# A change to a kernel

A Trainium2 kernel in raw Bass. Each change is traced through the code before it is run; then its result is given, and at the end why.

## The inputs

From the reference program:

~~~python
kernel_name = 'mk_metaformer_d1_conv_nchw256_r2_a0c168'
~~~

The reference program's inputs, by name, type and shape:

~~~text
x: float32 [64, 128, 32, 32]
L0_conv_loss: float32 []
L0_conv_w1: float32 [128, 128, 3, 3]
L0_conv_w2: float32 [128, 128, 1, 1]
L0_conv_b11: float32 [128]
L0_conv_b12: float32 [128]
L0_conv_b13: float32 [128]
L0_conv_b21: float32 [128]
L0_conv_b22: float32 [128]
L0_conv_b23: float32 [128]
L0_conv_a1: float32 [128]
L0_conv_a2: float32 [128]
L0_conv_g1m: float32 [128]
L0_conv_be1m: float32 [128]
L0_conv_m1m: float32 [128]
L0_conv_v1m: float32 [128]
L0_conv_g2m: float32 [128]
L0_conv_be2m: float32 [128]
L0_conv_m2m: float32 [128]
L0_conv_v2m: float32 [128]
L0_ffn_W_gat: float32 [128, 16]
L0_ffn_att_src: float32 [4, 4]
L0_ffn_att_dst: float32 [4, 4]
L0_ffn_b_gat: float32 [16]
L0_ffn_ln_gamma: float32 [16]
L0_ffn_ln_beta: float32 [16]
L0_ffn_W1: float32 [4, 128, 256]
L0_ffn_b1: float32 [4, 256]
L0_ffn_W2: float32 [4, 256, 128]
L0_ffn_b2: float32 [4, 128]
L0_ffn_edge_index: int32 [2, 524288]
~~~

## The kernel

This version passes the check below. Parts that the changes do not touch are left out, as marked.

~~~python
from contextlib import ExitStack, contextmanager
import concourse.bass as bass
from concourse import mybir
F32 = mybir.dt.float32
I32 = mybir.dt.int32
I16 = mybir.dt.int16
U16 = mybir.dt.uint16
BF16 = mybir.dt.bfloat16
ALU = mybir.AluOpType
ACT = mybir.ActivationFunctionType
AX = mybir.AxisListType
P = 128
EDGES = 524288
HALF = 32768
HEADS, EXPERTS = 4, 4
EDGE_COLS = EDGES // P
# ... lines 17 to 19 left out
SHIFT = HALF // 2 - LEAST
FLIP = 2 * SHIFT
ENTRIES = EDGES + HALF
RUN = ENTRIES // P
TAIL = RUN
CHUNKS = 68
COLS = RUN // CHUNKS
ROW = 24
BIG = 1e30
HIS = HALF // P
QUARTERS = 4
QCOLS = RUN // QUARTERS
WIDTH = RUN + P
SHIFT_BITS = 13
# ... lines 34 to 36 left out
TOK = 512
BLKS = TOK // P
TOKEN_TILES = HALF // TOK
# ... lines 40 to 43 left out
def rounds(eng, first, last, tail, unroll, body):
# ... lines 45 to 48 left out
        for at in range(first, first + unroll):
# ... lines 50 to 53 left out
def semaphores(nc, prefix, names):
    with ExitStack() as stack:
        signals = {n: stack.enter_context(nc.semaphore(f"{prefix}_{n}")) for n in names.split()}
        yield signals
        with nc.Block() as block:
            @block.gpsimd
            def _(pool):
                for s in signals.values():
                    pool.sem_clear(s)
def mixer(nc, io, tables):
    x, w1, w2 = io["x"], io["w1"], io["w2"]
    IMAGES, C, H, W = x.shape
# ... lines 66 to 71 left out
    LAST = IMAGES + 5
    FIRST, TAIL_ROUNDS = 8, 7
    x_d = x.rearrange("b c h w -> b c (h w)")
    xmid_d, norm_d, rows_d, agg = tables["xmid"], tables["norm"], tables["rows"], tables["agg"]
    with ExitStack() as ctx:
        def sb(name, shape, dt=F32): return ctx.enter_context(nc.sbuf_tensor(f"m_{name}", shape, dt))
        def ps(name, shape, dt=F32): return ctx.enter_context(nc.psum_tensor(f"m_{name}", shape, dt))
# ... lines 79 to 101 left out
        S = ctx.enter_context(semaphores(nc, "m", "par w params const ident dp sdv wsg wT x0 x1 x2 x3 x4 x5 xT1 st1 bn1 sd1 rc1 rs1 xt1 xnT1 xn sg1 conv z1 neg1 out1 sg2 "
             "conv2 z2 neg2 out2 xm xT2 st2 bn2 sd2 rc2 rs2 xt2 xnT2 tn rows rw stx0 stx1 stt0 stt1 str0 str1 xs hold still"))
        block = ctx.enter_context(nc.Block())
        def there(k, lag):
# ... lines 106 to 141 left out
        def _(pool):
# ... lines 143 to 148 left out
            for m in (identb, ident):
                last = pool.affine_select(out=m[:, :], in_=m[:, :], compare_op=ALU.not_equal, fill=1.0, base=0,
                                          pattern=[[-1, P]], channel_multiplier=1)
# ... lines 152 to 228 left out
            def go(i):
                n[0] += 1
                i.then_inc(S["dp"], 1)
                v.wait_ge(S["dp"], n[0])
# ... lines 233 to 369 left out
class Weights:
    def __init__(self, nc, ctx, io):
        def sb(n, shape): return ctx.enter_context(nc.sbuf_tensor(f"w_{n}", shape, F32))
        self.nc, self.io = nc, io
        self.w1 = sb("w1", [P, EXPERTS, HID * P]); self.w2 = sb("w2", [P, EXPERTS, HID, P]); self.b1 = sb("b1", [P, EXPERTS, HID]); self.b2 = sb("b2", [P, EXPERTS])
# ... lines 375 to 382 left out
class Outputs:
    STEPS, GAPS, AHEAD = EXPERTS * HID, EXPERTS * HID, 3
    def __init__(self, nc, ctx, weights, norm_d, kept_d, tiles):
        def ps(n, shape): return ctx.enter_context(nc.psum_tensor(f"o_{n}", shape, F32))
        self.nc, self.weights, self.norm_d, self.kept_d, self.TILES = nc, weights, norm_d, kept_d, tiles
        self.ROUNDS = tiles + 1
        self.S = ctx.enter_context(semaphores(nc, "o", "w ld0 ld1 ld2 ld3 hid gel y kept st0 st1"))
        self.hid_ps = ps("hid_ps", [P, 2, TOK]); self.y_ps = ps("y_ps", [P, 2, TOK])
# ... lines 391 to 394 left out
    def start_gpsimd(self, pool):
        pass
# ... lines 397 to 403 left out
        def sb(n, shape): return ctx.enter_context(self.nc.sbuf_tensor(f"o_{n}", shape, F32))
# ... lines 405 to 411 left out
        S = self.S
# ... lines 413 to 421 left out
    def vector(self, v, r, u):
        for _ in range(self.GAPS):
            u()
# ... lines 425 to 431 left out
        S, last = self.S, self.STEPS * self.TILES
# ... lines 433 to 453 left out
        S, last = self.S, self.STEPS * self.TILES
# ... lines 455 to 464 left out
class Pace:
    def __init__(self, parts, units, gaps):
        self.parts, self.units, self.gaps, self.passed, self.given = parts, units, gaps, 0, 0
# ... lines 468 to 472 left out
def sort_keys(nc, edges_d, keys_d, half, flag, other):
    PAIRS, CELL, RING = 4, 512, 4
    CHUNK = 2 * PAIRS
    CROSS = 2 * PART_BITS + 2
    with ExitStack() as ctx:
        def sb(name, shape, dt=F32): return ctx.enter_context(nc.sbuf_tensor(f"s{half}_{name}", shape, dt))
        ping = sb("ping", [P, EDGE_COLS]); pong = sb("pong", [P, EDGE_COLS]); upper = sb("upper", [P, EDGE_COLS])
        hi_half = sb("hi_half", [P, EDGE_COLS // 2])
        lane = sb("lane", [P, 8], I32); sign = sb("sign", [P, 8]); turn_sign = sb("turn_sign", [P, 8])
        ident = sb("ident", [P, P]); pad = sb("pad", [P, TAIL // P]); top = sb("top", [P, 1]); topf = sb("topf", [1, 1])
        u_a = sb("u_a", [P, HEAD_COLS]); u_b = sb("u_b", [P, HEAD_COLS])
        turned_ps = ctx.enter_context(nc.psum_tensor(f"s{half}_turned", [P, RING, CELL], F32))
        loaded, const, ident_ok, done, to_turn, turned, copied, tables, spent, stored, u_back, flagged, iota = (
# ... lines 486 to 490 left out
        def halves(ap, span, mirrored=False):
            v = ap.rearrange("p (g two h) -> p g two h", two=2, h=span)
            return v[:, :, 0, :], (v[:, :, 1, ::-1] if mirrored else v[:, :, 1, :])
        with ExitStack() as first:
            src, dst, word = (first.enter_context(nc.sbuf_tensor(f"s{half}_{n}", [P, EDGE_COLS], I32)) for n in ("src", "dst", "word"))
# ... lines 496 to 498 left out
            def _(sp):
                sp.dma_start(src[:, :], edge_rows[0]).then_inc(loaded, 16)
                sp.dma_start(dst[:, :], edge_rows[1]).then_inc(loaded, 16)
                if other: other.start_sync(sp)
                sp.wait_ge(const, 1)
                sp.dma_start(keys_d[0:1].rearrange("(a b) -> a b", a=1), pad[0:1, 0:1]).then_inc(stored, 16)
                sp.dma_start(keys_d[1 + EDGES + HALF:1 + EDGES + HALF + TAIL].rearrange("(a b) -> a b", a=P), pad[:, :]).then_inc(stored, 16)
                sp.wait_ge(stored, 32)
            @block.gpsimd
            def _(pool):
# ... lines 509 to 512 left out
                pool.affine_select(out=ident[:, :], in_=ident[:, :], compare_op=ALU.not_equal, fill=1.0, base=0,
                                   pattern=[[-1, P]], channel_multiplier=1).then_inc(ident_ok, 1)
# ... lines 515 to 518 left out
            def _(pe):
                if other: other.start_tensor(pe)
                if flag is not None:
                    pe.wait_ge(ident_ok, 1)
                    pe.wait_ge(flagged, 1)
                    pe.transpose(turned_ps[0:1, 0, 0:P], top[:, :], ident[:, :]).then_inc(flagged, 1)
            @block.scalar
            def _(act):
                if other: other.start_scalar(act)
            @block.vector
            def _(v):
                def go(i):
                    count[0] += 1
                    i.then_inc(done, 1)
                def settle():
                    v.wait_ge(done, count[0])
                edge_clamp, edge_op = ([float(HALF - SHIFT - 1)], ALU.min) if half == 0 else ([-float(SHIFT)], ALU.max)
                def words(word_f):
                    base = HALF * half + SHIFT
# ... lines 538 to 588 left out
        def target_of(b, x, c):
            if x % 2 == 0:
                return halves(b[:, c*CELL:(c+1)*CELL], spans[x])
            n, far = CELL // 2, EDGE_COLS // 2
# ... lines 593 to 623 left out
        block = ctx.enter_context(nc.Block())
# ... lines 625 to 642 left out
            def go(i):
                count[0] += 1
                i.then_inc(done, 1)
            def settle():
                v.wait_ge(done, count[0])
# ... lines 648 to 773 left out
        def _(pe):
# ... lines 775 to 800 left out
            for x in range(2):
# ... lines 802 to 804 left out
                for g in range(HEAD_COLS // P):
                    last = pe.transpose(turned_ps[:, 0, g*P:(g+1)*P], source[:, g*P:(g+1)*P], ident[:, :])
                last.then_inc(turned, 1)
class Places:
    def __init__(self, nc, ctx, half):
        def sb(name, shape, dt=F32): return ctx.enter_context(nc.sbuf_tensor(f"p{half}_{name}", shape, dt))
        self.index = sb("index", [P, RUN], U16); self.start = sb("start", [P, RUN], BF16)
# ... lines 812 to 868 stand in the diff
                def go(i):
                    n[0] += 1
                    i.then_inc(S["dv"], 1)
                def settle():
                    v.wait_ge(S["dv"], n[0])
                for q in range(QUARTERS):
                    cols = slice(q * QCOLS, (q + 1) * QCOLS)
                    v.wait_ge(S["key%d" % q], 16)
# ... lines 877 to 883 left out
                    go(v.tensor_tensor(kept.index[:, cols], mag[:, 1:QCOLS+1].bitcast(U16)[:, ::2], dfull[:, 1:QCOLS+1].bitcast(U16)[:, ::2], ALU.bitwise_xor))
                    go(v.tensor_tensor(kept.start[:, cols], seg[:, 1:QCOLS+1], seg[:, 0:QCOLS], ALU.not_equal))
                    if q == 0:
                        go(v.tensor_copy(kept.prev_seg[:, :], seg[:, 0:1]))
                        go(v.tensor_copy(kept.first_seg[:, :], seg[:, 1:2]))
                        go(v.tensor_scalar(kept.first[:, :], dfull[:, 1:2], 65535, None, ALU.bitwise_and))
# ... lines 890 to 937 stand in the diff
        def sb(name, shape, dt=F32): return during.enter_context(nc.sbuf_tensor(f"e{half}_{name}", shape, dt))
        def ps(name, shape, dt=F32): return during.enter_context(nc.psum_tensor(f"e{half}_{name}", shape, dt))
        zlast = keep("zlast", [P, ROW])
        x = make_experts(during) if make_experts else None
        index = sb("index", [P, 2, COLS], I32); one = sb("one", [P, 1])
# ... lines 943 to 952 stand in the diff
        LAST, TAIL_TURNS = CHUNKS + 1, 7
        def gathers_in(k): return not isinstance(k, int) or k < CHUNKS
        def attends(k): return not isinstance(k, int) or k >= 1
        res_rows = res_d.rearrange("(q f) r -> q (f r)", f=RUN)
        def gathered(eng, at, turn):
            eng.wait_ge(S["gat%d" % (at % 4)], 16 * COLS * (at // 4 + 1) + 16 * COLS * turn)
        with nc.Block() as block:
            @block.sync
            def _(sp):
                if x: x.start_sync(sp)
                def body(k, at, turn):
                    if attends(k):
                        q = (at - 1) % 2
                        need(sp, S["out"], k)
                        need(sp, S["top"], k)
                        sp.dma_start(res_rows[:, bass.ds((k - 1) * (COLS * ROW), COLS * ROW)],
                                     out[:, q, :, :].rearrange("p f r -> p (f r)")).then_inc(S["st%d" % q], 16)
                    if x: x.sync(sp, k, at, turn)
                rounds(sp, 6, LAST, TAIL_TURNS, 4, body)
                for q in range(2):
                    sp.wait_ge(S["st%d" % q], 16 * CHUNKS // 2)
                if x: x.end_sync(sp)
            @block.gpsimd
            def _(pool):
# ... lines 977 to 982 stand in the diff
                        need(pool, S["out"], k - 1)
                        pool.sem_inc(S["free"], 1)
                        for c in range(COLS):
                            pool.indirect_dma_start(got[:, at % 2, c, :], None, rows_d,
                                bass.IndirectOffsetOnAxis(ap=index[:, at % 2, c:c+1], axis=0)).then_inc(S["gat%d" % (at % 4)], 16)
# ... lines 988 to 995 stand in the diff
                    act.activation(index[:, at % 2, :], keys.index[:, bass.ds(k * COLS, COLS)], ACT.Copy).then_inc(S["idx"], 1)
                for k in range(2):
                    indices(k, k)
                act.wait_ge(S["const"], 1)
                def body(k, at, turn):
                    if attends(k):
# ... lines 1002 to 1011 left out
                    if attends(k):
# ... lines 1013 to 1015 left out
                        act.activation(kept[:, :, :], dif[:, 0, :, :], ACT.Exp).then_inc(S["exp"], 1)
                        act.activation(mx[:, at % 2, :, 0], mx[:, (at - 1) % 2, :, COLS], ACT.Copy)
                        act.activation(out[:, (at - 1) % 2, :, 20:24].rearrange("p c h -> p h c"), mx[:, (at - 1) % 2, :, 1:COLS+1], ACT.Copy).then_inc(S["top"], 1)
                    if x: x.scalar(act, k, at, turn)
                rounds(act, 6, LAST, TAIL_TURNS, 4, body)
            @block.vector
            def _(v):
# ... lines 1023 to 1028 stand in the diff
                        i = [0]
                        def go(ins):
                            i[0] += 1
                            ins.then_inc(S["proc"], 1)
                        def settle():
                            v.wait_ge(S["proc"], PROC * j + i[0])
                        if isinstance(k, int) and k == 1:
                            v.wait_ge(S["head"], 16)
                            v.tensor_copy(ad[:, 1, :, COLS-1], head0[:, 20:24]).then_inc(S["init"], 1)
                            v.memset(mx[:, 1, :, COLS], -BIG).then_inc(S["init"], 1)
# ... lines 1039 to 1061 left out
                        v.sem_inc(S["dif"], 1)
# ... lines 1063 to 1069 left out
                        for h in range(HEADS):
                            for w in range(EXPERTS):
                                ch = h * EXPERTS + w
                                go(v.tensor_tensor_scan(out[:, q, :, ch], kept[:, h, :], wgt[:, h, w, :], out[:, 1 - q, COLS-1, ch:ch+1], ALU.mult, ALU.add))
                        settle()
                        v.sem_inc(S["out"], 1)
                        assert i[0] == PROC, i[0]
# ... lines 1077 to 1082 stand in the diff
        during.close()
        gather_tokens(nc, ctx, keys, res_d, agg, half, gathers, zlast, finish)
def gather_tokens(nc, ctx, keys, res_d, agg, half, gathers, zlast, finish):
    def sb(name, shape, dt=F32): return ctx.enter_context(nc.sbuf_tensor(f"e{half}_{name}", shape, dt))
    def ps(name, shape, dt=F32): return ctx.enter_context(nc.psum_tensor(f"e{half}_{name}", shape, dt))
    def sem(name): return ctx.enter_context(nc.semaphore(f"g{half}_{name}"))
    CH = HEADS * (EXPERTS + 1)
    prev_seg, first_seg, last_seg, iota_f, pos, pos_i = keys.prev_seg, keys.first_seg, keys.last_seg, keys.iota_f, keys.pos, keys.pos_i
    ident = sb("g_ident", [P, P])
# ... lines 1092 to 1100 left out
    PER = 8
    tidx = sb("g_tidx", [P, 2, PER], I32); trow = sb("g_trow", [P, 2, PER, ROW]); tsum = sb("g_tsum", [P, 2, PER, HEADS]); trec = sb("g_trec", [P, 2, PER, HEADS])
    b_ps = ps("g_b_ps", [P, 512]); c_ps = ps("g_c_ps", [P, 512])
    S = dict(ctx.enter_context(semaphores(nc, f"g{half}", "const c2 dv pe act got idx agg dn free")))
    S.update({n: gathers(f"g{half}_{n}") for n in ("put", "tg0", "tg1")})
    TURNS = HIS // PER
    with nc.Block() as block:
        dv, pe_s = S["dv"], S["pe"]
        @block.gpsimd
        def _(pool):
            pool.memset(ident[:, :], 0.0).then_inc(S["const"], 1)
            pool.wait_ge(S["const"], 1)
            pool.iota(lane_i[:, :], [[0, 1]], base=RUN - 1, channel_multiplier=RUN)
            pool.affine_select(out=ident[:, :], in_=ident[:, :], compare_op=ALU.not_equal, fill=1.0, base=0, pattern=[[-1, P]], channel_multiplier=1).then_inc(S["const"], 1)
            pool.wait_ge(S["got"], 1)
            pool.indirect_dma_start(row[:, :], None, res_d, bass.IndirectOffsetOnAxis(ap=at_i[:, :], axis=0)).then_inc(S["put"], 16)
            pool.wait_ge(S["got"], 2)
            pool.indirect_dma_start(res_d, bass.IndirectOffsetOnAxis(ap=to_i[:, :], axis=0), new[:, :], None,
                                    bounds_check=ENTRIES - 1, oob_is_err=False).then_inc(S["put"], 16)
            pool.wait_ge(S["put"], 32)
            def body(k, at, turn):
                if not isinstance(k, int) or k < TURNS:
                    need(pool, S["idx"], k + 1)
                    need(pool, S["agg"], k - 1)
                    pool.sem_inc(S["free"], 1)
                    for c in range(PER):
                        pool.indirect_dma_start(trow[:, at % 2, c, :], None, res_d,
                            bass.IndirectOffsetOnAxis(ap=tidx[:, at % 2, c:c+1], axis=0)).then_inc(S["tg%d" % (at % 2)], 16)
# ... lines 1129 to 1131 left out
        def _(pe):
            pe.wait_ge(S["const"], 2)
            pe.wait_ge(S["c2"], 1)
            pe.transpose(b_ps[:, 0:P], one_lo[:, :], ident[:, :]).then_inc(pe_s, 1)
            pe.wait_ge(S["c2"], 2)
            pe.matmul(b_ps[:, P:P+HIS], one_lo_t[:, :], pos[:, :], start=True, stop=True).then_inc(pe_s, 1)
# ... lines 1138 to 1143 left out
            pe.transpose(c_ps[:, 448:448+CH], ss[:, 0:P], ident[0:CH, 0:CH]).then_inc(pe_s, 1)
        @block.scalar
        def _(act):
            act.wait_ge(S["act"], 1)
            act.activation(ee[:, :, :], dd[:, :, :], ACT.Exp).then_inc(S["act"], 1)
            act.wait_ge(S["act"], 3)
            act.activation(e2[:, :, :], d2[:, :, :], ACT.Exp).then_inc(S["act"], 1)
# ... lines 1151 to 1153 left out
            def go(i):
                n[0] += 1
                i.then_inc(dv, 1)
                v.wait_ge(dv, n[0])
# ... lines 1158 to 1241 left out
class Gates:
    NAMES = "con dv moments eps"
    def __init__(self, nc, ctx, io, S, name, width, split):
        self.split = split
        self.STEPS = 20 + 4 * (EXPERTS - 1) + (2 * PARTS - 1 + PARTS - 1 if split else 1)
        def sb(n, shape, dt=F32): return ctx.enter_context(nc.sbuf_tensor(f"{name}_{n}", shape, dt))
        D = HEADS * EXPERTS
        self.D, self.width, self.S, self.io = D, width, S, io
# ... lines 1250 to 1264 left out
    def vector(self, v, g, agg, result):
        dv, m, width, D = self.S["dv"], self.S["moments"], self.width, self.D
        cen, sq, mu, var, sd, rs, top = (t[:, :] if len(t.shape) == 2 else t[:, :, :] for t in (self.cen, self.sq, self.mu, self.var, self.sd, self.rs, self.top))
        sc, won, beats, ex, gate = self.sc, self.won, self.beats, self.ex, self.g
# ... lines 1269 to 1271 left out
        def go(i):
            n[0] += 1
            i.then_inc(dv, 1)
            v.wait_ge(dv, self.STEPS * g + n[0])
        v.wait_ge(self.S["con"], 48)
        go(v.tensor_tensor(cen, agg, row(0), ALU.add))
        go(v.reduce_sum(mu, cen, axis=AX.X))
# ... lines 1279 to 1281 left out
        go(v.reduce_sum(var, sq, axis=AX.X))
# ... lines 1283 to 1316 left out
class Upper:
    WEIGHINGS, FIRST = 4, 4
    def __init__(self, nc, ctx, io, weights, norm_d, mid_d, out_d, gate_d, agg):
        self.nc, self.weights, self.norm_d, self.mid_d, self.out_d, self.gate_d, self.agg = nc, weights, norm_d, mid_d, out_d, gate_d, agg
        def sb(n, shape): return ctx.enter_context(nc.sbuf_tensor(f"ex_{n}", shape, F32))
        def ps(n, shape): return ctx.enter_context(nc.psum_tensor(f"ex_{n}", shape, F32))
        self.S = ctx.enter_context(semaphores(nc, "ex", "const ident gated gtp gtc gst ld0 ld1 hid gel y stt add fin go st0 st1 " + Gates.NAMES))
        self.gates = Gates(nc, ctx, io, self.S, "ex", HIS // self.WEIGHINGS, False)
        self.ident = sb("ident", [P, P]); self.ordered = sb("ordered", [P, 2 * P]); self.rows = sb("rows", [P, 2 * P])
# ... lines 1326 to 1335 left out
    def start_gpsimd(self, pool):
        S = self.S
        self.gates.gpsimd(pool)
        pool.memset(self.ident[:, :], 0.0).then_inc(S["const"], 1)
        pool.wait_ge(S["const"], 1)
        pool.affine_select(out=self.ident[:, :], in_=self.ident[:, :], compare_op=ALU.not_equal, fill=1.0, base=0,
                           pattern=[[-1, P]], channel_multiplier=1).then_inc(S["ident"], 1)
    def load(self, sp, at, turn):
        u = (at + 1 - self.FIRST) % 2
        S, n = self.S, at + 1 - self.FIRST
# ... lines 1346 to 1350 left out
        S, t = self.S, k - self.FIRST
# ... lines 1352 to 1360 left out
        sp.sem_inc(S["go"], 1)
# ... lines 1362 to 1370 left out
        S = self.S
# ... lines 1372 to 1380 left out
        S, n = self.S, HIS // self.WEIGHINGS
# ... lines 1382 to 1392 left out
        S = self.S
# ... lines 1394 to 1416 left out
        S = self.S
# ... lines 1418 to 1428 left out
        S = self.S
# ... lines 1430 to 1446 left out
            v.tensor_tensor(self.acc_ps[:, :], self.acc_ps[:, :], self.z[:, e % 2, :], ALU.add).then_inc(S["add"], 1)
# ... lines 1448 to 1450 left out
def tile_of(d, half, at, turn, unroll, ahead=0):
# ... lines 1452 to 1454 left out
class GateRows:
    def __init__(self, nc, sb, ps, S, parts):
        self.S, self.parts = S, parts
        self.lane_i = sb("lane_i", [G, 1], I32); self.lane = sb("lane", [G, 2], I32); self.lf = sb("lf", [G, 2])
        self.choose = sb("choose", [G, EXPERTS, P], BF16); self.onesb = sb("onesb", [G, P], BF16); self.ident = sb("ident", [P, P], BF16)
        self.staged = sb("staged", [P, 2, BLKS, G], BF16); self.turned = sb("turned", [G, 2, TOK], BF16)
        self.turned_ps = ps("turned_ps", [P, 2 * TOK], BF16)
    def start_gpsimd(self, pool):
        S = self.S
        pool.iota(self.lane_i[:, :], [[0, 1]], base=0, channel_multiplier=1)
        pool.memset(self.onesb[:, :], 1.0)
        pool.memset(self.ident[:, :], 0.0).then_inc(S["lane"], 1)
        pool.wait_ge(S["lane"], 1)
        pool.affine_select(out=self.ident[:, :], in_=self.ident[:, :], compare_op=ALU.not_equal, fill=1.0, base=0, pattern=[[-1, P]], channel_multiplier=1).then_inc(S["ident"], 1)
# ... lines 1469 to 1485 left out
def finish_lower(nc, io, mid_d, out_d, kept_d, res_d, agg, parts, pos_i, gathers):
    PER, TURNS, GROUP = 2 * BLKS, HIS // (2 * BLKS), 8
    with ExitStack() as ctx:
        def sb(n, shape, dt=F32): return ctx.enter_context(nc.sbuf_tensor(f"c_{n}", shape, dt))
        def ps(n, shape, dt=F32): return ctx.enter_context(nc.psum_tensor(f"c_{n}", shape, dt))
        S = dict(ctx.enter_context(semaphores(nc, "c", "prep lane ident ld0 ld1 ld2 ld3 gst gtp gt sel mul sum fin go st0 st1 st2 st3 idx agg dn free gated " + Gates.NAMES)))
# ... lines 1492 to 1496 left out
        kept = sb("kept", [P, 4, EXPERTS, TOK]); xm = sb("xm", [P, 4, TOK]); o = sb("o", [P, 4, TOK])
# ... lines 1498 to 1512 left out
        with nc.Block() as block:
# ... lines 1514 to 1521 left out
                def body(k, at, pair):
                    for t, u, j in tiles(k, at):
                        need(sp, S["fin"], t + 1)
                        sp.dma_start(out_d[k - GROUP, :, j*TOK:(j+1)*TOK], o[:, u, :]).then_inc(S["st%d" % u], 16)
                        load(t + 4, k - GROUP + 2, u, j)
# ... lines 1527 to 1546 left out
                def body(k, at, pair):
                    need(pool, S["idx"], k + 1)
                    need(pool, S["agg"], k - 1)
                    pool.sem_inc(S["free"], 1)
                    for c in range(PER):
                        pool.indirect_dma_start(trow[:, at, c, :], None, res_d,
                            bass.IndirectOffsetOnAxis(ap=tidx[:, at, c:c+1], axis=0)).then_inc(S["tg%d" % at], 16)
# ... lines 1554 to 1563 left out
                        pe.sem_inc(S["go"], 1)
# ... lines 1565 to 1573 left out
                def body(k, at, pair):
                    for t, u, j in tiles(k, at):
                        need(act, S["gtp"], t - 1)
                        act.activation(rows.staged[:, j, :, :], parts[:, bass.ds(t * BLKS, BLKS), :], ACT.Identity).then_inc(S["gst"], 1)
                        need(act, S["gtp"], t + 1)
                        need(act, S["sel"], (t - 1) * EXPERTS)
                        act.activation(rows.turned[:, j, :], rows.turned_ps[0:G, 0:TOK], ACT.Identity).then_inc(S["gt"], 1)
# ... lines 1581 to 1587 left out
            def _(v):
                n = [0]
                def go(i):
                    n[0] += 1
                    i.then_inc(S["prep"], 1)
                    v.wait_ge(S["prep"], n[0])
# ... lines 1594 to 1596 left out
                def body(k, at, pair):
                    if not isinstance(k, int) or k + 1 < TURNS:
                        if not isinstance(k, int) or k >= 1:
                            v.wait_ge(S["tg%d" % (1 - at)], 16 * PER * (pair + at))
                        v.tensor_copy(tidx[:, 1 - at, :], pos_i[:, bass.ds((k + 1) * PER, PER)]).then_inc(S["idx"], 1)
# ... lines 1602 to 1609 left out
                    v.tensor_tensor(agg[:, bass.ds(k * PER, PER), :].rearrange("p b (h x) -> p b h x", x=EXPERTS),
                                    trow[:, at, :, 0:16].rearrange("p b (h x) -> p b h x", x=EXPERTS),
                                    trec[:, :, :].unsqueeze(3).broadcast_to([P, PER, HEADS, EXPERTS]), ALU.mult).then_inc(S["agg"], 1)
                def weigh(k, at, pair):
                    for t, u, j in tiles(k, at):
                        v.wait_ge(S["ld%d" % u], 32 * (pair - GROUP // 2 + 1))
                        need(v, S["sum"], 3 * (t - 1))
                        for e in range(EXPERTS):
                            need(v, S["sel"], t * EXPERTS + e + 1)
                            v.tensor_tensor(weighed[:, j, e, :], kept[:, u, e, :], gate_ps[:, e, :], ALU.mult).then_inc(S["mul"], 1)
# ... lines 1620 to 1627 left out
                for group in range(GROUPS + 1):
                    if group < GROUPS:
# ... lines 1630 to 1638 left out
                        v.wait_ge(S["agg"], GROUP * (group + 1))
                        cols = slice(PER * GROUP * group, PER * GROUP * (group + 1))
                        weights.vector(v, group, agg[:, cols, :], parts[:, cols, :])
                        v.sem_inc(S["gated"], 1)
                    else:
                        turns(v, group, weigh)
def program(nc, io, out):
    IMAGES, C, H, W = io["x"].shape
    M = IMAGES * H * W
    keys = [nc.dram_tensor(f"keys{h}", [1 + ENTRIES + TAIL], F32, kind="Internal").ap() for h in range(2)]
# ... lines 1649 to 1652 left out
    kept = nc.dram_tensor("kept", [TOKEN_TILES, P, EXPERTS, TOK], F32, kind="Internal").ap()
    gate = nc.dram_tensor("gate", [TOKEN_TILES, 1, EXPERTS * TOK], F32, kind="Internal").ap()
    out_d = out.rearrange("b c h w -> b c (h w)")
    edges = io["edge_index"]
    with ExitStack() as ctx:
        agg = ctx.enter_context(nc.sbuf_tensor("agg", [P, M // P, 16], F32))
        gathers = lambda name: ctx.enter_context(nc.semaphore(name))
        flag = ctx.enter_context(nc.sbuf_tensor("flag", [1, 1], I32))
        mixer(nc, io, dict(xmid=mid, norm=norm, rows=rows.rearrange("(b j p) r -> b p j r", j=H*W//P, p=P), agg=agg[:, :, :], ROW=ROW))
        weights = Weights(nc, ctx, io)
# ... lines 1663 to 1675 stand in the diff
            attention(nc, low, rows, res[0], agg[:, :, :], 0, gathers,
                      lambda c: Upper(nc, c, io, weights, norm, mid, out_d, gate, agg[:, HIS:2*HIS, :]),
                      lambda places: finish_lower(nc, io, mid, out_d, kept, res[0], agg[:, :, :], parts[:, :, :], places, gathers))
_INS = ['x', 'L0_conv_w1', 'L0_conv_w2', 'L0_conv_b11', 'L0_conv_b12', 'L0_conv_b13', 'L0_conv_b21', 'L0_conv_b22', 'L0_conv_b23',
        'L0_conv_a1', 'L0_conv_a2', 'L0_conv_g1m', 'L0_conv_be1m', 'L0_conv_m1m', 'L0_conv_v1m', 'L0_conv_g2m', 'L0_conv_be2m',
        'L0_conv_m2m', 'L0_conv_v2m', 'L0_ffn_W_gat', 'L0_ffn_att_src', 'L0_ffn_att_dst', 'L0_ffn_b_gat', 'L0_ffn_ln_gamma',
        'L0_ffn_ln_beta', 'L0_ffn_W1', 'L0_ffn_b1', 'L0_ffn_W2', 'L0_ffn_b2', 'L0_ffn_edge_index']
def kernel(**inputs):
# ... lines 1684 to 1689 left out
    for name in _INS:
# ... lines 1691 to 1693 left out
        io[short] = nc.dram_tensor(f"in_{name}_dram", a.shape, _mybir.dt.from_np(a.dtype), kind="ExternalInput").ap()
    shape = inputs["x"].shape
# ... lines 1696 to 1699 left out
~~~

## The check

Each version is built for the chip and then run in the instruction-level simulator with its race detector on. The run must end, and the outputs must be finite and agree with the reference within bounds. A version can fail by a data race, a semaphore race, a deadlock, NaN or inf, wrong values, a read of memory that it has not written, or a refusal by the build. The simulator fills memory that was never written with NaN and refuses most reads of bytes that still belong to an earlier tile.

## Change 1, to the kernel above

~~~diff
--- before.py
+++ after.py
@@ -812,57 +812,18 @@
         self.prev_seg, self.first_seg, self.last_seg = (sb(n, [P, 1]) for n in ("prev_seg", "first_seg", "last_seg"))
         self.first = sb("first", [P, 1], I32)
         self.iota_f = sb("iota_f", [P, HIS]); self.pos = sb("pos", [P, HIS]); self.pos_i = sb("pos_i", [P, HIS], I32)
-def places(nc, keys_d, half, kept):
-    BLOCKS, GROUP = WIDTH // P, 7
+def decode(nc, keys_d, half, kept):
     with ExitStack() as ctx:
         def sb(name, shape, dt=F32): return ctx.enter_context(nc.sbuf_tensor(f"q{half}_{name}", shape, dt))
         key = sb("key", [P, QUARTERS, QCOLS + 1], I32)
         sgn, mag, low, seg, dfull = (sb(n, [P, QCOLS + 1], I32) for n in ("sgn", "mag", "low", "seg", "dfull"))
-        gap = sb("gap", [P, RUN], BF16); lag = sb("lag", [P, RUN], I16)
-        word = sb("word", [P, WIDTH], I16); bit = sb("bit", [P, WIDTH], I16); moved = sb("moved", [P, WIDTH], I16)
-        spot = sb("spot", [P, WIDTH], I32); value = sb("value", [P, WIDTH])
-        ident = sb("ident", [P, P]); ones = sb("ones", [P, P]); upto = sb("upto", [P, P])
-        lane_i = sb("lane_i", [P, 1], I32); iota_i = sb("iota_i", [P, HIS], I32)
-        lane = sb("lane", [P, 1]); rim = sb("rim", [P, 1]); whole = sb("whole", [P, 1]); corner = sb("corner", [P, P])
-        n_of = sb("n_of", [P, 2]); ahead_i = sb("ahead_i", [P, 1], I32); off_i = sb("off_i", [P, 1], I32); block_i = sb("block_i", [P, 1], I32)
-        lead = sb("lead", [P, 1]); block0 = sb("block0", [P, 1])
-        hot = key[:, :, :].rearrange("p q c -> p (q c)")[:, 0:2*GROUP*HIS].bitcast(F32).rearrange("p (i g h) -> p i g h", i=2, g=GROUP)
-        sum_ps = ctx.enter_context(nc.psum_tensor(f"q{half}_sum_ps", [P, 512], F32))
-        pos_ps = ctx.enter_context(nc.psum_tensor(f"q{half}_pos_ps", [P, 512], F32))
-        S = ctx.enter_context(semaphores(nc, f"q{half}", "key0 key1 key2 key3 const lines dv summed hot hit"))
+        S = ctx.enter_context(semaphores(nc, f"q{half}", "key0 key1 key2 key3 dv"))
         with nc.Block() as block:
             @block.sync
             def _(sp):
                 for q in range(QUARTERS):
                     rows = keys_d[q * QCOLS:q * QCOLS + P * RUN].rearrange("(p f) -> p f", f=RUN)[:, 0:QCOLS + 1]
                     sp.dma_start(key[:, q, :].bitcast(F32), rows).then_inc(S["key%d" % q], 16)
-            @block.gpsimd
-            def _(pool):
-                pool.memset(word[:, 0:P], 0.0)
-                pool.memset(ident[:, :], 0.0)
-                pool.memset(ones[:, :], 1.0)
-                pool.memset(upto[:, :], 1.0).then_inc(S["const"], 1)
-                pool.wait_ge(S["const"], 1)
-                pool.iota(lane_i[:, :], [[0, 1]], base=0, channel_multiplier=1)
-                pool.iota(iota_i[:, :], [[1, HIS]], base=0, channel_multiplier=0)
-                pool.affine_select(out=ident[:, :], in_=ident[:, :], compare_op=ALU.not_equal, fill=1.0, base=0, pattern=[[-1, P]], channel_multiplier=1)
-                pool.affine_select(out=upto[:, :], in_=upto[:, :], compare_op=ALU.is_ge, fill=0.0, base=0, pattern=[[1, P]], channel_multiplier=-1).then_inc(S["const"], 1)
-                pool.iota(spot[:, :], [[1, WIDTH]], base=-P - 1, channel_multiplier=RUN).then_inc(S["lines"], 1)
-            @block.tensor
-            def _(pe):
-                pe.wait_ge(S["const"], 2)
-                pe.wait_ge(S["summed"], 1)
-                pe.matmul(sum_ps[:, 0:2], upto[:, :], n_of[:, :], start=True, stop=True)
-                pe.matmul(sum_ps[:, 2:4], ones[:, :], n_of[:, :], start=True, stop=True).then_inc(S["summed"], 1)
-                for m in range(BLOCKS + 1):
-                    if m < BLOCKS and m % GROUP == 0:
-                        pe.wait_ge(S["hot"], m // GROUP + 1)
-                    if m == BLOCKS:
-                        pe.wait_ge(S["hot"], BLOCKS // GROUP + 1)
-                    left = value[:, m*P:(m+1)*P] if m < BLOCKS else corner[:, :]
-                    last = pe.matmul(pos_ps[:, 0:HIS], left, hot[:, (m // GROUP) % 2, m % GROUP, :], start=(m == 0), stop=(m == BLOCKS))
-                    if m % GROUP == GROUP - 1 or m == BLOCKS:
-                        last.then_inc(S["hit"], 1)
             @block.vector
             def _(v):
                 n = [0]
@@ -890,48 +851,118 @@
                     if q == QUARTERS - 1:
                         go(v.tensor_copy(kept.last_seg[:, :], seg[:, QCOLS:QCOLS+1]))
                     settle()
-                go(v.reduce_sum(n_of[:, 0:1], kept.start[:, :], axis=AX.X)); settle()
-                go(v.tensor_copy(n_of[:, 1:2], n_of[:, 0:1])); settle()
-                v.sem_inc(S["summed"], 1)
-                go(v.tensor_scalar(gap[:, :], kept.start[:, :], -1.0, 1.0, ALU.mult, ALU.add)); settle()
-                v.wait_ge(S["const"], 2)
-                go(v.tensor_copy(kept.iota_f[:, :], iota_i[:, :]))
-                go(v.tensor_copy(lane[:, :], lane_i[:, :])); settle()
-                go(v.tensor_scalar(rim[:, :], lane[:, :], P - 1.0, 1000.0, ALU.is_lt, ALU.mult)); settle()
-                go(v.tensor_scalar(rim[:, :], rim[:, :], HIS - 1.0, None, ALU.add)); settle()
-                v.wait_ge(S["summed"], 2)
-                go(v.tensor_scalar(whole[:, :], sum_ps[:, 2:3], float(HALF), ENTRIES - 1.0, ALU.is_equal, ALU.mult)); settle()
-                go(v.tensor_scalar(corner[:, :], ident[:, :], whole[:, :], None, ALU.mult))
-                go(v.scalar_tensor_tensor(out=ahead_i[:, :], in0=sum_ps[:, 0:1], scalar=P - 1.0, in1=n_of[:, 0:1], op0=ALU.add, op1=ALU.subtract)); settle()
-                go(v.tensor_scalar(off_i[:, :], ahead_i[:, :], P - 1, None, ALU.bitwise_and))
-                go(v.tensor_scalar(block_i[:, :], ahead_i[:, :], 7, None, ALU.logical_shift_right)); settle()
-                go(v.tensor_scalar(lead[:, :], off_i[:, :], -1.0, float(P), ALU.mult, ALU.add))
-                go(v.tensor_scalar(block0[:, :], block_i[:, :], -1.0, None, ALU.add)); settle()
-                go(v.tensor_tensor_scan(lag[:, :], gap[:, :], gap[:, :], lead[:, :], ALU.add, ALU.max)); settle()
-                go(v.tensor_tensor(word[:, P:WIDTH], lag[:, :], kept.start[:, :], ALU.mult)); settle()
-                for b in range(SHIFT_BITS):
-                    B = 1 << b
-                    far, near = word[:, B:WIDTH], word[:, 0:WIDTH-B]
-                    go(v.tensor_scalar(bit[:, B:WIDTH], far, b, 1, ALU.logical_shift_right, ALU.bitwise_and)); settle()
-                    go(v.tensor_tensor(moved[:, B:WIDTH], far, bit[:, B:WIDTH], ALU.mult)); settle()
-                    go(v.tensor_tensor(far, far, moved[:, B:WIDTH], ALU.subtract)); settle()
-                    go(v.tensor_tensor(near, near, moved[:, B:WIDTH], ALU.add)); settle()
-                v.wait_ge(S["lines"], 1)
-                go(v.scalar_tensor_tensor(out=value[:, :], in0=word[:, :], scalar=0.0, in1=spot[:, :], op0=ALU.is_gt, op1=ALU.mult)); settle()
-                go(v.tensor_tensor(value[:, :], value[:, :], word[:, :], ALU.add)); settle()
-                for m in range(BLOCKS + 1):
-                    if m % GROUP == 0 and m // GROUP >= 2:
-                        v.wait_ge(S["hit"], m // GROUP - 1)
-                    out = hot[:, (m // GROUP) % 2, m % GROUP, :]
-                    if m < BLOCKS:
-                        last = v.tensor_scalar(out, kept.iota_f[:, :], block0[:, :], float(m), ALU.subtract, ALU.is_equal)
-                    else:
-                        last = v.tensor_scalar(out, kept.iota_f[:, :], rim[:, :], None, ALU.is_equal)
-                    if m % GROUP == GROUP - 1 or m == BLOCKS:
-                        last.then_inc(S["hot"], 1)
-                v.wait_ge(S["hit"], BLOCKS // GROUP + 1)
-                go(v.tensor_copy(kept.pos[:, :], pos_ps[:, 0:HIS]))
-                go(v.tensor_copy(kept.pos_i[:, :], pos_ps[:, 0:HIS])); settle()
+class Ends:
+    BLOCKS, GROUP, FIRST = WIDTH // P, 7, CHUNKS - 6
+    BITS = (None, None, range(0, 4), range(4, 8), range(8, 11), range(11, SHIFT_BITS), None)
+    def __init__(self, nc, ctx, half, kept, x, pos_ps):
+        self.kept = kept
+        def sb(name, shape, dt=F32): return ctx.enter_context(nc.sbuf_tensor(f"q{half}_{name}", shape, dt))
+        self.word, self.bit, self.moved = (sb(n, [P, WIDTH], I16) for n in ("word", "bit", "moved"))
+        self.gap = self.bit[:, 0:RUN].bitcast(BF16); self.lag = self.moved[:, 0:RUN]
+        span = self.GROUP * P
+        self.spot = sb("spot", [P, span], I32)
+        if x:
+            self.there = x.z[:, :, :].rearrange("p q t -> p (q t)")[:, 0:span]
+            self.value = x.hh[:, :, :].rearrange("p q t -> p (q t)")[:, 0:2*span].rearrange("p (q c) -> p q c", c=span)
+            self.hot = x.gate[:, :, :, :].rearrange("p q e t -> p (q e t)")[:, 0:2*self.GROUP*HIS].rearrange("p (q g h) -> p q g h", q=2, g=self.GROUP)
+        else:
+            self.there = sb("there", [P, span])[:, :]; self.value = sb("value", [P, 2, span])[:, :, :]; self.hot = sb("hot", [P, 2, self.GROUP, HIS])[:, :, :, :]
+        self.ident = sb("ident", [P, P]); self.ones = sb("ones", [P, P]); self.upto = sb("upto", [P, P]); self.corner = sb("corner", [P, P])
+        self.lane_i = sb("lane_i", [P, 1], I32); self.iota_i = sb("iota_i", [P, HIS], I32)
+        self.lane = sb("lane", [P, 1]); self.rim = sb("rim", [P, 1]); self.whole = sb("whole", [P, 1])
+        self.n_of = sb("n_of", [P, 2]); self.ahead_i = sb("ahead_i", [P, 1], I32); self.off_i = sb("off_i", [P, 1], I32); self.block_i = sb("block_i", [P, 1], I32)
+        self.lead = sb("lead", [P, 1]); self.block0 = sb("block0", [P, 1])
+        self.pos_ps = pos_ps
+        self.S = ctx.enter_context(semaphores(nc, f"q{half}", "const dv summed hot hit"))
+        self.n = 0
+    def start_gpsimd(self, pool):
+        S = self.S
+        pool.memset(self.word[:, 0:P], 0.0)
+        pool.memset(self.ident[:, :], 0.0)
+        pool.memset(self.ones[:, :], 1.0)
+        pool.memset(self.upto[:, :], 1.0).then_inc(S["const"], 1)
+        pool.wait_ge(S["const"], 1)
+        pool.iota(self.lane_i[:, :], [[0, 1]], base=0, channel_multiplier=1)
+        pool.iota(self.iota_i[:, :], [[1, HIS]], base=0, channel_multiplier=0)
+        pool.iota(self.spot[:, :], [[1, self.GROUP * P]], base=-P - 1, channel_multiplier=RUN)
+        pool.affine_select(out=self.ident[:, :], in_=self.ident[:, :], compare_op=ALU.not_equal, fill=1.0, base=0, pattern=[[-1, P]], channel_multiplier=1)
+        pool.affine_select(out=self.upto[:, :], in_=self.upto[:, :], compare_op=ALU.is_ge, fill=0.0, base=0, pattern=[[1, P]], channel_multiplier=-1).then_inc(S["const"], 1)
+    def tensor(self, pe, k):
+        S, BLOCKS, GROUP = self.S, self.BLOCKS, self.GROUP
+        if k == self.FIRST:
+            pe.wait_ge(S["const"], 2)
+            pe.wait_ge(S["summed"], 1)
+            pe.matmul(self.pos_ps[:, 0:2], self.upto[:, :], self.n_of[:, :], start=True, stop=True)
+            pe.matmul(self.pos_ps[:, 2:4], self.ones[:, :], self.n_of[:, :], start=True, stop=True).then_inc(S["summed"], 1)
+        if k == CHUNKS:
+            for m in range(BLOCKS + 1):
+                if m < BLOCKS and m % GROUP == 0:
+                    pe.wait_ge(S["hot"], m // GROUP + 1)
+                if m == BLOCKS:
+                    pe.wait_ge(S["hot"], BLOCKS // GROUP + 1)
+                left = self.value[:, (m // GROUP) % 2, m % GROUP * P:(m % GROUP + 1) * P] if m < BLOCKS else self.corner[:, :]
+                last = pe.matmul(self.pos_ps[:, :], left, self.hot[:, (m // GROUP) % 2, m % GROUP, :], start=(m == 0), stop=(m == BLOCKS))
+                if m % GROUP == GROUP - 1 or m == BLOCKS:
+                    last.then_inc(S["hit"], 1)
+    def go(self, i):
+        self.n += 1
+        i.then_inc(self.S["dv"], 1)
+    def vector(self, v, k):
+        S, kept, go, word, bit, moved = self.S, self.kept, self.go, self.word, self.bit, self.moved
+        def settle():
+            v.wait_ge(S["dv"], self.n)
+        if k == self.FIRST:
+            go(v.reduce_sum(self.n_of[:, 0:1], kept.start[:, :], axis=AX.X)); settle()
+            go(v.tensor_copy(self.n_of[:, 1:2], self.n_of[:, 0:1])); settle()
+            v.sem_inc(S["summed"], 1)
+            go(v.tensor_scalar(self.gap, kept.start[:, :], -1.0, 1.0, ALU.mult, ALU.add)); settle()
+            v.wait_ge(S["const"], 2)
+            go(v.tensor_copy(kept.iota_f[:, :], self.iota_i[:, :]))
+            go(v.tensor_copy(self.lane[:, :], self.lane_i[:, :])); settle()
+            go(v.tensor_scalar(self.rim[:, :], self.lane[:, :], P - 1.0, 1000.0, ALU.is_lt, ALU.mult)); settle()
+            go(v.tensor_scalar(self.rim[:, :], self.rim[:, :], HIS - 1.0, None, ALU.add)); settle()
+        elif k == self.FIRST + 1:
+            v.wait_ge(S["summed"], 2)
+            go(v.tensor_scalar(self.whole[:, :], self.pos_ps[:, 2:3], float(HALF), ENTRIES - 1.0, ALU.is_equal, ALU.mult)); settle()
+            go(v.tensor_scalar(self.corner[:, :], self.ident[:, :], self.whole[:, :], None, ALU.mult))
+            go(v.scalar_tensor_tensor(out=self.ahead_i[:, :], in0=self.pos_ps[:, 0:1], scalar=P - 1.0, in1=self.n_of[:, 0:1], op0=ALU.add, op1=ALU.subtract)); settle()
+            go(v.tensor_scalar(self.off_i[:, :], self.ahead_i[:, :], P - 1, None, ALU.bitwise_and))
+            go(v.tensor_scalar(self.block_i[:, :], self.ahead_i[:, :], 7, None, ALU.logical_shift_right)); settle()
+            go(v.tensor_scalar(self.lead[:, :], self.off_i[:, :], -1.0, float(P), ALU.mult, ALU.add))
+            go(v.tensor_scalar(self.block0[:, :], self.block_i[:, :], -1.0, None, ALU.add)); settle()
+            go(v.tensor_tensor_scan(self.lag, self.gap, self.gap, self.lead[:, :], ALU.add, ALU.max)); settle()
+            go(v.tensor_tensor(word[:, P:WIDTH], self.lag, kept.start[:, :], ALU.mult)); settle()
+        elif k < CHUNKS:
+            for b in self.BITS[k - self.FIRST]:
+                B = 1 << b
+                far, near = word[:, B:WIDTH], word[:, 0:WIDTH-B]
+                go(v.tensor_scalar(bit[:, B:WIDTH], far, b, 1, ALU.logical_shift_right, ALU.bitwise_and)); settle()
+                go(v.tensor_tensor(moved[:, B:WIDTH], far, bit[:, B:WIDTH], ALU.mult)); settle()
+                go(v.tensor_tensor(far, far, moved[:, B:WIDTH], ALU.subtract)); settle()
+                go(v.tensor_tensor(near, near, moved[:, B:WIDTH], ALU.add)); settle()
+        else:
+            BLOCKS, GROUP = self.BLOCKS, self.GROUP
+            for m in range(BLOCKS + 1):
+                q, g = (m // GROUP) % 2, m // GROUP
+                if m % GROUP == 0 and g >= 2:
+                    v.wait_ge(S["hit"], g - 1)
+                if m % GROUP == 0 and m < BLOCKS:
+                    cols = slice(g * GROUP * P, (g + 1) * GROUP * P)
+                    go(v.tensor_scalar(self.there, self.spot[:, :], float(g * GROUP * P), None, ALU.add)); settle()
+                    go(v.scalar_tensor_tensor(out=self.value[:, q, :], in0=word[:, cols], scalar=0.0, in1=self.there, op0=ALU.is_gt, op1=ALU.mult)); settle()
+                    go(v.tensor_tensor(self.value[:, q, :], self.value[:, q, :], word[:, cols], ALU.add)); settle()
+                out = self.hot[:, q, m % GROUP, :]
+                if m < BLOCKS:
+                    last = v.tensor_scalar(out, kept.iota_f[:, :], self.block0[:, :], float(m), ALU.subtract, ALU.is_equal)
+                else:
+                    last = v.tensor_scalar(out, kept.iota_f[:, :], self.rim[:, :], None, ALU.is_equal)
+                if m % GROUP == GROUP - 1 or m == BLOCKS:
+                    last.then_inc(S["hot"], 1)
+    def end_vector(self, v):
+        v.wait_ge(self.S["hit"], self.BLOCKS // self.GROUP + 1)
+        self.go(v.tensor_copy(self.kept.pos[:, :], self.pos_ps[:, :]))
+        self.go(v.tensor_copy(self.kept.pos_i[:, :], self.pos_ps[:, :]))
+        v.wait_ge(self.S["dv"], self.n)
 def attention(nc, keys, rows_d, res_d, agg, half, gathers, make_experts=None, finish=None):
     with ExitStack() as ctx, ExitStack() as during:
         def keep(name, shape, dt=F32): return ctx.enter_context(nc.sbuf_tensor(f"e{half}_{name}", shape, dt))
@@ -943,10 +974,11 @@
         got = sb("got", [P, 2, COLS, ROW]); head0 = sb("head0", [P, ROW])
         adv = sb("adv", [P, HEADS, COLS]); ad = sb("ad", [P, 2, HEADS, COLS]); e = sb("e", [P, HEADS, COLS])
         mx = sb("mx", [P, 2, HEADS, COLS + 1]); dif = sb("dif", [P, 2, HEADS, COLS])
-        near = ps("near", [P, 512]); beside = ps("beside", [P, HEADS * COLS])[:, :]
+        near = ps("near", [P, 512]); flags = ps("flags", [P, 512]); beside = flags[:, 0:HEADS*COLS]
         kept = near[:, 0:HEADS*COLS].rearrange("p (h c) -> p h c", c=COLS); fresh = beside.rearrange("p (h c) -> p h c", c=COLS)
         start, cont, cut = (near[:, (HEADS+i)*COLS:(HEADS+1+i)*COLS] for i in range(3)); den = sb("den", [P, HEADS, COLS])
         wgt = sb("wgt", [P, HEADS, EXPERTS, COLS]); out = sb("out", [P, 2, COLS, ROW])
+        ends = Ends(nc, during, half, keys, x, flags[:, 512-HIS:512])
         S = dict(during.enter_context(semaphores(nc, f"e{half}", "const idx mask init proc dif exp top out st0 st1 last free")))
         S.update({n: gathers(f"e{half}_{n}") for n in ("gat0", "gat1", "gat2", "gat3", "head")})
         PROC = 35
@@ -977,6 +1009,7 @@
                 pool.indirect_dma_start(head0[:, :], None, rows_d, bass.IndirectOffsetOnAxis(ap=keys.first[:, :], axis=0)).then_inc(S["head"], 16)
                 pool.memset(one[:, :], 1.0).then_inc(S["const"], 1)
                 if x: x.start_gpsimd(pool)
+                ends.start_gpsimd(pool)
                 def body(k, at, turn):
                     if gathers_in(k):
                         need(pool, S["idx"], k + 1)
@@ -988,8 +1021,11 @@
                 rounds(pool, 6, LAST, TAIL_TURNS, 4, body)
             @block.tensor
             def _(pe):
-                if x:
-                    rounds(pe, 6, LAST, TAIL_TURNS, 4, lambda k, at, turn: x.tensor(pe, k, at, turn))
+                def body(k, at, turn):
+                    if x: x.tensor(pe, k, at, turn)
+                    if isinstance(k, int) and k >= ends.FIRST:
+                        ends.tensor(pe, k)
+                rounds(pe, 6, LAST, TAIL_TURNS, 4, body)
             @block.scalar
             def _(act):
                 def indices(k, at):
@@ -1023,6 +1059,8 @@
                 def body(k, at, turn):
                     if x and isinstance(k, int) and k < x.WEIGHINGS:
                         x.weigh_vector(v, k)
+                    if isinstance(k, int) and k >= ends.FIRST:
+                        ends.vector(v, k)
                     if attends(k):
                         q = (at - 1) % 2
                         j = k - 1
@@ -1077,6 +1115,7 @@
                     if x:
                         x.vector(v, k, at, turn)
                 rounds(v, 6, LAST, TAIL_TURNS, 4, body)
+                ends.end_vector(v)
                 v.wait_ge(S["top"], CHUNKS)
                 v.tensor_copy(zlast[:, :], out[:, (CHUNKS - 1) % 2, COLS-1, :]).then_inc(S["last"], 1)
                 v.wait_ge(S["last"], 1)
@@ -1663,13 +1702,13 @@
         with ExitStack() as c0:
             sort_keys(nc, edges, keys[0], 0, flag[:, :], Outputs(nc, c0, weights, norm, kept, TOKEN_TILES))
         low = Places(nc, ctx, 0)
-        places(nc, keys[0], 0, low)
+        decode(nc, keys[0], 0, low)
         high = nc.values_load(flag[0:1, 0:1], min_val=0, max_val=1)
         with nc.If(high):
             sort_keys(nc, edges, keys[1], 1, None, None)
             with ExitStack() as c2:
                 upper = Places(nc, c2, 1)
-                places(nc, keys[1], 1, upper)
+                decode(nc, keys[1], 1, upper)
                 attention(nc, upper, rows, res[1], agg[:, :, :], 1, gathers)
         with ExitStack() as c1:
             parts = c1.enter_context(nc.sbuf_tensor("parts", [P, HIS, G], BF16))
~~~

### Trace

1. Hunks in order.
   - `places` becomes `decode`. It loses its gpsimd and tensor blocks and `sum_ps`/`pos_ps`, and keeps `key0..3` and `dv`.
   - New class `Ends` holds `word`, `bit` and `moved` (I16, 4480 columns each), `spot`, the constants, semaphores `const dv summed hot hit`, and aliases on `x.z`, `x.hh`, `x.gate`.
   - In `attention`, `beside` becomes `flags[:, 0:HEADS*COLS]` of a 512-column PSUM tensor. `Ends` receives `flags[:, 512-HIS:512]` as `pos_ps`.
   - Pool gains `ends.start_gpsimd`. PE always runs `rounds`, with `ends.tensor` from `k >= FIRST`. Vector gains `ends.vector` before the attention part, and `end_vector` after the rounds.
   - `program` calls `decode` twice.

2. Sizes. ENTRIES = 524288 + 32768 = 557056, RUN = 4352, COLS = 64, WIDTH = 4480, HIS = 256 and `BLOCKS` = WIDTH // P = 35. `GROUP` = 7 gives 5 full groups. `FIRST` = 62 and LAST = 69. With `rounds(…, 6, LAST, 7, 4, body)`, the rolled part would be 6..61 (56 trips, 14 of 4) and the integer tail 62..68. That matches `isinstance(k, int) and k >= ends.FIRST`. `BITS[k - FIRST]` is indexed 2..5 for k = 64..67, covering bits 0..12. The body of `rounds` is left out. The head integers 0..5 are below 62, so each `Ends` stage is emitted once and `self.n` agrees with `dv`.

3. Does the removed `lines` wait leave `spot` unordered? The iota of `spot` now precedes the last `affine_select … .then_inc(S["const"], 1)` on Pool, and Vector runs `v.wait_ge(S["const"], 2)` at k = 62. Each Q7 core takes its own instructions in order, and an instruction completes when all eight are done, so the second increment covers `spot`, `lane_i`, `iota_i` and the memset of `word[:, 0:P]`. Closed.

4. Do the aliases `gap` on `bit` and `lag` on `moved` get clobbered? At k = 63 the scan reads `gap` and writes `lag`, then settles. `word` takes `lag * start` and settles. Only at k = 64 is `bit[:, B:WIDTH]` written. Closed by those settles.

5. Counts at k = 68. `hot` is raised at m = 6, 13, 20, 27, 34 and 35, so 6 times. PE waits for 1..5 at m = 0, 7, 14, 21, 28, and for 6 at m = 35. `hit` is raised 6 times by PE. Vector waits for `hit` ≥ 1 at g = 2, ≥ 3 at g = 4 and ≥ 4 at m = 35. Slot q = 0 is refilled by g = 2 only after group 0's matmuls, and m = 35 reuses q = 1 after group 3. `there` has one copy, but its reader settles before the next write. `end_vector` waits for 6 before reading `pos_ps`. No slot error and no cycle appears here.

6. Does `summed` race? Vector raises it to 1, PE waits for 1 and raises it to 2, and Vector waits for 2 at k = 63. It is a strict handover. Vector at 63 waits for PE at 62, whose `x.tensor(pe, 62)` comes first. The lines of `x.tensor` are left out, but x's Vector work for 62 is already issued by then. No cycle shows.

7. Values. `there` = spot + 896·g, where `spot` starts at -P-1 with 4352 per lane. That equals the old `spot` at column 896·g + c. Magnitudes stay below 2^24, so fp32 holds them exactly. The m = 0 matmul has `start=True`, the rest accumulate, and `corner` is added last as before.

8. Aliases on `x`. Upper has 64 tiles from k = 4, so the last is at k = 67, and `ends.vector` writes `there`, `value` and `hot` only at k = 68. `gate` must hold 3584 columns, `hh` 1792 and `z` 896. The declarations and `x.vector`'s waits on `y` are left out, so nothing is rested on them. The half-1 branch owns its three buffers.

9. Space. `Ends` adds 3·8960 + 3584 + 4·512 + 1024 plus a few small tensors, near 33.6 KB per partition for half 0. The total cannot be formed because Upper's tensors are left out. PSUM: the tensor that holds `beside` is declared with 512 columns where it had 256. The remaining tensors are likewise unseen.

10. Who shares the bank of `flags`? `flags` is [P, 512] fp32, 2 KiB, the size of one bank, if it starts on a bank boundary. Columns 0..255 are `beside`/`fresh`, the attention's per-chunk scratch. Columns 256..511 receive PE matmuls. Formerly `pos_ps` was its own [P, 512] tensor in a block where no attention ran. The Trainium skill's PSUM page says two engines on one bank and quadrant at the same time raise a collision even at disjoint columns, and that guarding must be by bank × quadrant, not by address. The question is therefore whether a semaphore separates PE's writes from accesses to `fresh`.

11. First meeting, k = 62. Vector does `v.sem_inc(S["summed"], 1)`, then `gap`, `lane` and `rim`, then falls into `attends(62)`, chunk 61's attention. No wait on `summed` ≥ 2 stands there; it stands only at `k == self.FIRST + 1`, after that attention part. PE performs `pos_ps[:, 0:2]` and `[:, 2:4]` whenever it finishes `x.tensor(pe, 62)`. Nothing shown orders these two writes against `fresh` of chunk 61.

12. Second meeting, k = 68. After m = 35 Vector raises `hot` to 6 and goes straight on to chunk 67's attention. The last wait before that was `hit` ≥ 4, so group 4's seven 256-column fp32 matmuls and the corner matmul can still be running. `v.wait_ge(self.S["hit"], 6)` comes only in `end_vector`, after `rounds`. Chunk 67's use of `beside` thus lies between these two points, with no edge to PE.

13. Could data dependence in the attention part close this? Its waits shown are on `proc`, `init`, and Scalar's `exp` and `top`; none comes from PE's `Ends` work. The exact lines that touch `fresh` are left out, but it is allocated for this per-chunk work, and `near` alone has only 64 spare columns. The bytes are disjoint, so a byte-only comparison would see nothing; a comparison by bank would.

14. Weighing. Counts, slots, aliases inside `Ends`, and values close on the shown lines. The sizes of `x`'s buffers and the memory totals stay open. The fault found is PE writing the upper half of the `flags` bank while Vector's attention uses the lower half, first at k = 62 and again at k = 68, with no semaphore between. The forecast is a data race by PSUM bank conflict. The doubt is whether the check compares by bank, and the unseen accesses to `fresh`.

Verdict before the run: it fails with a data race (chance of passing: 42 in 100).

### Result

The version failed with a data race.

~~~text
PsumBankConflict: PSUM bank conflict (core 0): Activation WRITE(e0_flags) and the earlier PE WRITE(e0_flags) both use PSUM bank 7, partitions 0-31, and nothing orders them: the earlier instruction is PE instruction #6461 and engine Activation is only synchronized with PE instructions through #6453.
Prior Instruction I-21600 :  PE Matmult wait:S[q0_hot]>=6 out=[dt.float32@e0_flags_set+256:[[512, 128], [1, 256]]] in=[dt.float32@ex_gate_set+1792:[[4096, 128], [1, 256]], dt.float32@q0_corner_set:[[128, 128], [1, 128]]] start_tensor_calc=False stop_tensor_calc=True tile_size=(128, 128) tile_position=(0, 0)  update:S[q0_hit]++1
Current Instruction I-22119 : ACT Activation wait:S[e0_dif]>=68 out=[dt.float32@e0_flags_set:[[512, 128], [1, 256]]] in=[dt.float32@e0_dif_set+256:[[512, 128], [1, 256]], 0, 1, 0] func=ActivationFunctionType.Exp 
~~~

## Trying a fix

Step 12 found it: PE #6461 is the `corner` matmul (`q0_hot` >= 6), and #6453 ends group 3, the last that `hit` >= 4 covers. Activation's `Exp` after `e0_dif` >= 68 meets it in bank 7. Step 11's k = 62 gap needs the same ordering.

~~~diff
--- before.py
+++ after.py
@@ -915,5 +915,4 @@
             go(v.reduce_sum(self.n_of[:, 0:1], kept.start[:, :], axis=AX.X)); settle()
             go(v.tensor_copy(self.n_of[:, 1:2], self.n_of[:, 0:1])); settle()
-            v.sem_inc(S["summed"], 1)
             go(v.tensor_scalar(self.gap, kept.start[:, :], -1.0, 1.0, ALU.mult, ALU.add)); settle()
             v.wait_ge(S["const"], 2)
@@ -923,4 +922,5 @@
             go(v.tensor_scalar(self.rim[:, :], self.rim[:, :], HIS - 1.0, None, ALU.add)); settle()
         elif k == self.FIRST + 1:
+            v.sem_inc(S["summed"], 1)
             v.wait_ge(S["summed"], 2)
             go(v.tensor_scalar(self.whole[:, :], self.pos_ps[:, 2:3], float(HALF), ENTRIES - 1.0, ALU.is_equal, ALU.mult)); settle()
@@ -959,6 +959,6 @@
                 if m % GROUP == GROUP - 1 or m == BLOCKS:
                     last.then_inc(S["hot"], 1)
+            v.wait_ge(S["hit"], BLOCKS // GROUP + 1)
     def end_vector(self, v):
-        v.wait_ge(self.S["hit"], self.BLOCKS // self.GROUP + 1)
         self.go(v.tensor_copy(self.kept.pos[:, :], self.pos_ps[:, :]))
         self.go(v.tensor_copy(self.kept.pos_i[:, :], self.pos_ps[:, :]))
~~~

Vector now waits for `hit` >= 6 before it raises `dif` for chunk 67, which orders Activation's write. PE needs only the sixth `hot`, already raised. At k = 63 `summed` is raised and awaited together, so the sums fall between two chunks and wait on nothing from `x.vector` at k = 63. A deadlock would need the unseen Vector work of k = 62 to depend on PE at k = 63, which is unlikely. Hidden faults in the aliases remain the main doubt. Chance of passing: 77 in 100.

The patched version passed the check.

The run confirms that the three hunks together clear the reported conflict; the patched version was not run on a chip. The bank stays shared, but PE's writes to it are now ordered, so the patch cures the fault. It gives up PE's overlap with attention for the corner and group 4 at k = 68, and in half 1, which has no `x`, at k = 62. No run tested the `summed` hunk alone. The forecast's "unlikely" rested on left-out lines; no deadlock arose.

## Why change 1 failed

The deciding rule, from the Trainium skill's PSUM page, is to guard by bank × quadrant, not by address. In the kernel before the change, `places` had its own PSUM tensors and finished in its own block before attention began, so its PSUM accesses could not overlap attention's and no wait between the two was needed.

A chip would be harmed when the accesses overlap: the page reports PE and ScalarE writes to one bank × quadrant colliding even at disjoint columns, with `PSUM_COLLISION` and the ScalarE write mostly dropped. On chip: not run.

The trace in hindsight. Step 12 decided it, with the k = 68 window. The result settles step 14's doubt that the check compares by bank.

Step 14's "while Vector's attention uses the lower half" does not name the engine of the reported access: that is an Activation write, released by `dif`. Its "first at k = 62" is not borne out: the reported pair is at k = 68. For half 0 the k = 62 matmuls follow `x.tensor(pe, 62)`, which likely waits on work issued after chunk 61's Exp; those lines are left out. Half 1 has no `x`, so step 11's gap stands there in the printed lines, and the patched version closes it, though no message reported it. That chunk 61's Exp comes before the sums rests on Vector's wait for `exp`, which is left out. Steps 8, 9 and 13 leave open what the left-out lines hold. Step 13 also misstates the waits shown: in Vector's attention part they are on `proc` and `head`; `init` and `exp` are printed only as increments, and Vector's wait on `top` comes after `rounds`.

To carry over. When two uses share a PSUM bank, check every pair of engines that access the same 32-partition quadrant of it for a semaphore chain, over the last iterations too, whatever columns they touch.
